# A change to a kernel

A Trainium2 kernel in raw Bass. Each change is traced through the code before it is run; then its result is given, and at the end why.

## The inputs

The reference program's inputs, by name, type and shape:

~~~text
L0_attn_x: float32 [2, 2048, 256]
L0_attn_Wq: float32 [256, 256]
L0_attn_bq: float32 [256]
L0_attn_Wk: float32 [256, 256]
L0_attn_bk: float32 [256]
L0_attn_Wv: float32 [256, 256]
L0_attn_bv: float32 [256]
L0_attn_Wo: float32 [256, 256]
L0_attn_bo: float32 [256]
L0_attn_alpha: float32 []
L0_ffn_w_gate: float32 [704, 256]
L0_ffn_w_up: float32 [704, 256]
L0_ffn_w_down: float32 [256, 704]
L1_attn_Wqkv: float32 [768, 256]
L1_attn_bqkv: float32 [768]
L1_attn_Wout: float32 [256, 256]
L1_attn_bout: float32 [256]
L1_attn_proj: float32 [16, 16, 64]
L1_ffn_router_W: float32 [256, 8]
L1_ffn_router_b: float32 [8]
L1_ffn_ln_g: float32 [8, 256]
L1_ffn_ln_b: float32 [8, 256]
L1_ffn_W1: float32 [8, 256, 1024]
L1_ffn_b1: float32 [8, 1024]
L1_ffn_W2: float32 [8, 1024, 256]
L1_ffn_b2: float32 [8, 256]
~~~

## The kernel

This version passes the check below. Parts that the changes do not touch are left out, as marked.

~~~python
from contextlib import ExitStack
import concourse.bass as bass
from concourse import mybir
ALU = mybir.AluOpType
ACT = mybir.ActivationFunctionType
AX = mybir.AxisListType
F32 = mybir.dt.float32
BF16 = mybir.dt.bfloat16
I32 = mybir.dt.int32
U32 = mybir.dt.uint32
P = 128
B, T, D = 2, 2048, 256
N = B * T
KC = D // P
NT = N // P
# ... lines 16 to 18 left out
PAIRS = B * HP
CH = 512
QB = T // CH
TPC = CH // P
NPART = 3
ROWS = 6 * HD
AUG = 6 * QB
Q_PARTS = (0, 0, 1, 1, 0, 2)
K_PARTS = (0, 1, 0, 1, 2, 0)
RAW, LEFT, RIGHT, KEY = range(4)
OFF = T - P
# ... lines 30 to 36 stand in the diff
        @block.gpsimd
        def _(pool):
            for n, sem in s.items():
                pool.sem_clear(sem)
                if n not in FROM_ZERO:
                    pool.sem_inc(sem, 1)
    return s
def up_to(n):
    return n + 1
def stage_tables(nc, g, a):
    with ExitStack() as ctx:
        s = open_block(nc, ctx, "loaded dist expd ident cdist cexp csplit ctr cev wstored prep", "t_")
# ... lines 49 to 54 left out
        ps = ctx.enter_context(nc.psum_tensor("ps_t", [QB * TB, NPART, P], BF16))
        toep, grow, csc, ident, nalpha, sel = g["toep"], g["grow"], g["csc"], g["ident"], g["nalpha"], g["sel"]
        with nc.Block() as block:
            @block.gpsimd
            def _(pool):
# ... lines 60 to 67 left out
                pool.memset(ident[:], 0.0).then_inc(s["ident"], 1)
                pool.wait_ge(s["ident"], up_to(1))
                pool.affine_select(out=ident[:], in_=ident[:], compare_op=ALU.not_equal, fill=1.0,
                                   base=0, pattern=[[-1, P]], channel_multiplier=1).then_inc(s["ident"], 1)
            @block.vector
            def _(dve):
# ... lines 74 to 77 left out
                dve.tensor_scalar(w4[:], c4[:], -1.0, -CH / 2, ALU.mult, ALU.add).then_inc(s["cdist"], 1)
                dve.wait_ge(s["cdist"], up_to(1))
                dve.scalar_tensor_tensor(wr[:], c4[:], 1.0 - CH / 2, w4[:], ALU.add, ALU.max).then_inc(s["cdist"], 1)
# ... lines 81 to 94 left out
                dve.wait_ge(s["ident"], up_to(2))
                dve.tensor_copy(identb[:], ident[:]).then_inc(s["csplit"], 1)
                for hh in range(2):
                    dve.tensor_tensor(sel[:, hh * (HD + 1):(hh + 1) * (HD + 1)],
                                      ident[:, 32 * hh:32 * hh + HD + 1],
                                      ident[:, 64 + 32 * hh:64 + 32 * hh + HD + 1], ALU.add).then_inc(s["prep"], 1)
# ... lines 101 to 120 left out
            def _(sp):
                sp.dma_start(g["alpha"][:], a["alpha"].partition_broadcast(P)).then_inc(s["loaded"], 16)
# ... lines 123 to 129 left out
def stage_project(nc, g, a):
    with ExitStack() as ctx:
# ... lines 132 to 141 left out
        with nc.Block() as block:
# ... lines 143 to 148 left out
            def _(sp):
                for i, n in enumerate(("WqT", "WkT", "WvT")):
                    sp.dma_start(w[:, i], a[n].rearrange("(c p) n -> p c n", p=P)).then_inc(s["wload"], 16)
                sp.dma_start(bv[:], a["bv"].partition_broadcast(P)).then_inc(s["wload"], 16)
# ... lines 153 to 160 left out
                with sp.Fori(0, B) as b:
# ... lines 162 to 165 left out
                    sp.dma_start(g["vscr"][bass.ds(b * HP, HP)].rearrange("a p n -> p a n"),
                                 vsb[:, bass.ds(b * HP, HP)].rearrange("p a t h d -> p a (t h d)")).then_inc(s["vout"], 16)
# ... lines 168 to 171 left out
            def _(pe):
                pe.wait_ge(s["wload"], up_to(64))
# ... lines 174 to 190 left out
            def _(act):
                for b, qp, par, n in chunks(act):
                    c = n * 2 + par
                    for jt in range(2):
# ... lines 195 to 203 left out
                        for var in (RAW, KEY, LEFT, RIGHT):
                            if var in (LEFT, RIGHT):
                                act.wait_ge(s["scaled"], up_to(c * 4 + 2 * jt + var))
                            act.activation(part[:, jt, var, 0, :], full[:, jt, var, :], ACT.Copy).then_inc(s["hi"], 1)
            @block.gpsimd
            def _(pool):
                for b, qp, par, n in chunks(pool):
                    c = n * 2 + par
                    pool.wait_ge(s["v_ps"], up_to(c * TPC))
                    pool.dma_start(xc[:, par], a["xT"].rearrange("(c p) n -> p c n", p=P)[
                        :, :, bass.ds(b * T + qp * (2 * CH) + par * CH, CH)]).then_inc(s[f"xload{par}"], 16)
# ... lines 215 to 220 left out
            def _(dve):
                dve.wait_ge(s["wload"], up_to(64))
# ... lines 223 to 226 left out
                for b, qp, par, n in chunks(dve):
# ... lines 228 to 243 left out
                    for tt in range(TPC):
                        dve.wait_ge(s["v_ps"], up_to(c * TPC + tt + 1))
                        dst = vsb[:, bass.ds(b * HP, HP), bass.ds(qp * (2 * TPC) + par * TPC + tt, 1), :, 0:HD]
                        dve.tensor_tensor(dst.rearrange("p a o h d -> p (a o) h d"),
                                          pv[:, tt, 0:D].rearrange("p (a h d) -> p a h d", a=HP, h=2),
                                          bv[:].rearrange("p (a h d) -> p a h d", a=HP, h=2),
                                          ALU.add).then_inc(s["v_ev"], 1)
def hold(eng, sem, value, passed, from_zero=False):
    eng.wait_ge(sem, value) if from_zero else eng.wait_ge(sem, up_to(value))
    eng.sem_inc(passed)
class Pair:
    def __init__(self, it, c):
        self.it, self.c, self.par = it, c, c % 2
    def times(self, k):
        return self.it * (2 * k) + self.c * k
    def half(self):
        return self.it + self.c // 2
# ... lines 261 to 322 left out
def stage_attention(nc, g, a):
    with ExitStack() as ctx:
# ... lines 325 to 343 left out
        toep, csc, ident, sel = g["toep"], g["csc"], g["ident"], g["sel"]
# ... lines 345 to 373 left out
        with nc.Block() as block:
            @block.sync
            def _(sp):
# ... lines 377 to 393 left out
                def turned_max(j):
# ... lines 395 to 410 left out
                    sp.dma_start(mb[:, j.par].rearrange("p h t -> p (h t)"),
                                 g["mrow"].rearrange("a p -> (a p)").partition_broadcast(P)).then_inc(s["mbc"], 16)
# ... lines 413 to 437 left out
            def _(pe):
                def body(_, this, nxt):
                    for kind, n, slot, ahead in body_steps(this, nxt):
# ... lines 441 to 446 left out
                        if kind == "tile":
                            hh, rest = divmod(n, TB * QB)
                            qt, kc = divmod(rest, QB)
                            if n == 0:
                                pe.wait_ge(s[f"p1load{whose.par}"], up_to(whose.half() * 384 + 384))
# ... lines 452 to 455 left out
                        elif kind == "turn":
                            pe.wait_ge(s["mred"], up_to(nxt.times(1) + 1))
                            pe.transpose(ps_r[0:2 * TB, bank, 0:P], nm[:], ident[:]).then_inc(s["ring_full"], 1)
                        elif kind == "score":
                            qb, kb, diag = s_unit(n)
                            if n == 0:
                                pe.wait_ge(s[f"p2load{this.par}"], up_to(this.half() * 384 + 384))
                            if n == 1:
                                pe.wait_ge(s[f"mload{this.par}"], up_to(this.half() * 256 + 256))
# ... lines 465 to 475 left out
                        elif kind == "value":
                            qb, kb, diag = e_unit(n)
                            if n == 0:
                                pe.wait_ge(s[f"vload{this.par}"], up_to(this.half() * 16 + 16))
# ... lines 480 to 482 left out
                            for hh in range(2):
                                q = 2 * (n % 2) + hh
                                mm = pe.matmul(ps_o[32 * q:32 * q + VW, qb % 2, :], vp[this.par][:, kb, hh, :],
                                               prob[:, n % RING, hh, :], start=(n % TB < 2), stop=(n % TB >= TB - 2),
                                               skip_group_check=True)
# ... lines 488 to 496 left out
            def _(dve):
                def body(_, this, nxt):
                    for kind, n, slot, ahead in body_steps(this, nxt):
# ... lines 500 to 528 left out
                        elif kind == "sum":
                            if n == 0:
                                dve.wait_ge(s[f"stored{this.par}"], up_to(this.half() * 16))
# ... lines 532 to 534 left out
                            dve.reciprocal(rec[:].unsqueeze(3), got[:, :, :, HD:HD + 1]).then_inc(s["rec"], 1)
# ... lines 536 to 541 left out
            def _(pool):
                def body(_, this, nxt):
# ... lines 544 to 547 left out
                    for k in range(TB):
# ... lines 549 to 551 left out
                        pool.tensor_tensor(tb[:, k % DIAGS], tb[:, k % DIAGS], toep[:, col:col + CH].unsqueeze(1)
                                           .broadcast_to([P, 2, CH]), ALU.mult).then_inc(s["decayed"], 1)
                        pool.wait_ge(s["decayed"], up_to(this.times(TB) + k + 1))
                        pool.tensor_tensor(tb[:, k % DIAGS], tb[:, k % DIAGS], mb[:, this.par, :, qb * CH:(qb + 1) * CH],
                                           ALU.add).then_inc(s["less"], 1)
                walk(body)(pool)
            @block.scalar
            def _(act):
                def body(_, this, nxt):
# ... lines 561 to 563 left out
                    def evacuate(qb):
                        act.wait_ge(s["value"], up_to(this.times(UNITS) + (qb + 1) * TB + PV0))
                        act.wait_ge(s["ring_full"], up_to(first_slot(this) + (slots[qb - 1] + 1 if qb else 0)))
                        act.activation(ot[:], ps_o[:, qb % 2, :], ACT.Copy).then_inc(s["evac"], 1)
                    e_diags = [n for n in range(UNITS) if e_unit(n)[2]]
                    for n in range(UNITS):
                        qb, kb, diag = e_unit(n)
                        if not diag:
                            mine = place_in(EXP_ORDER, n, SCORE_ORDER)
                            if SCORE_ORDER[(mine - 1) % TB] == "d":
# ... lines 574 to 576 left out
                                act.activation(tb[:, k % DIAGS], ps_s[:, (mine - 1) % 2], ACT.Copy).then_inc(s["copied"], 1)
# ... lines 578 to 593 left out
FT = -(-F // P)
# ... lines 595 to 599 left out
def quantize(dve, done, base, x, out, scale, inv, v, m):
# ... lines 601 to 615 left out
    dve.scalar_tensor_tensor(v, v, NUDGE, m, ALU.mult, ALU.add).then_inc(done, 1)
# ... lines 617 to 620 left out
def stage_ffn_weights(nc, g, a):
    with ExitStack() as ctx:
# ... lines 623 to 630 left out
        for kc in range(KC):
# ... lines 632 to 638 left out
        with nc.Block() as block:
# ... lines 640 to 647 left out
            def _(dve):
# ... lines 649 to 654 left out
                for i, group in enumerate(groups):
                    dve.wait_ge(s["tr"], up_to(i + 1))
# ... lines 657 to 666 left out
            def _(pe):
                for i, group in enumerate(groups):
# ... lines 669 to 673 left out
                    mm.then_inc(s["tr"], 1)
# ... lines 675 to 686 left out
def root(act, s, k, mv, rstd, eps):
    act.wait_ge(s["stat"], up_to(k * (2 * TPC) + 2 * TPC))
    act.activation(rstd.unsqueeze(2), mv[:, :, 1:2], ACT.Sqrt, bias=eps).then_inc(s["root"], 1)
def stage_attention_out(nc, g, a):
    with ExitStack() as ctx:
# ... lines 692 to 697 left out
        aT = ctx.enter_context(nc.sbuf_tensor("aT", [P, TPC, KC, P], F32))
# ... lines 699 to 707 left out
        ps_t = ctx.enter_context(nc.psum_tensor("ps_ot", [P, 2, TPC, P], F32))
        ps_y = ctx.enter_context(nc.psum_tensor("ps_oy", [P, TPC, CH], F32))
        ps_q = ctx.enter_context(nc.psum_tensor("ps_oq", [P, 2, TPC, P], F32))
        ident = g["ident"]
        with nc.Block() as block:
# ... lines 713 to 764 left out
            def _(act):
                act.wait_ge(s["eps"], up_to(1))
                def turned(b, qp, par, n, c):
# ... lines 768 to 790 left out
            def _(dve):
                dve.wait_ge(s["w"], up_to(32))
                dve.wait_ge(s["z"], up_to(TPC))
                for b, qp, par, n, c in chunks(dve):
# ... lines 795 to 798 left out
                    for t in range(TPC):
                        dve.wait_ge(s["inv"], up_to(c * (TPC + 1) + t + 1))
                        dve.wait_ge(s["y"], up_to(c * TPC + t + 1))
                        dve.tensor_tensor(z[:, t, :], z[:, t, :], ps_y[:, t, 0:D], ALU.add).then_inc(s["z"], 1)
# ... lines 803 to 820 left out
def stage_ffn(nc, g, a):
    with ExitStack() as ctx:
# ... lines 823 to 830 left out
        hT = ctx.enter_context(nc.sbuf_tensor("hT", [P, 2, FT, P], F32))
# ... lines 832 to 838 left out
        ps_u = [ctx.enter_context(nc.psum_tensor(f"ps_u{i}", [P, 3 * CH], F32)) for i in range(2)]
        ps_t = ctx.enter_context(nc.psum_tensor("ps_ht", [P, FT // 2, P], F32))
        ps_d = ctx.enter_context(nc.psum_tensor("ps_d", [P, CH], F32))
        ident = g["ident"]
        cuts = [(0, CH), (CH, 2 * CH), (2 * CH, 2 * F)]
        with nc.Block() as block:
# ... lines 845 to 855 left out
            def _(pool):
                pool.memset(eps[:], EPS).then_inc(s["eps"], 1)
                pool.memset(st[0:1, 0, 0:1], 0.0).then_inc(s["up"], TPC)
                pool.wait_ge(s["eps"], up_to(1))
                for par, n, c in chunks(pool):
                    hold(pool, s["z"], c * TPC, s["passed"])
                    pool.tensor_copy(x1c[:], g["x1"][:, bass.ds(n * (2 * TPC) + par * TPC, TPC), :]).then_inc(s["x1"], 1)
                    hold(pool, s["norm"], c * TPC + TPC, s["passed"])
                    pool.tensor_copy(g["x1"][:, bass.ds(n * (2 * TPC) + par * TPC, TPC), :], x2c[:]).then_inc(s["eps"], 1)
                pool.wait_ge(s["eps"], up_to(B * QB + 1))
            @block.sync
            def _(sp):
                for par, n, c in chunks(sp):
                    hold(sp, s["up"], c * TPC, s["passed"])
                    sp.dma_start(xs[:, par], g["xqT"][:, :, bass.ds(n * (2 * CH) + par * CH, CH)]).then_inc(s[f"xload{par}"], 16)
            @block.tensor
            def _(pe):
                def up(par, n, t, u):
# ... lines 874 to 877 left out
                    for kc in range(KC):
                        for lo, hi in cuts:
                            mm = pe.matmul(ps_u[t % 2][:, lo:hi], xs[:, par, kc, t * P:(t + 1) * P],
                                           g["wgu"][:, kc, lo:hi], start=(kc == 0), stop=(kc == KC - 1),
                                           skip_group_check=True)
                    mm.then_inc(s["up"], 1)
                def down(t, u):
                    pe.wait_ge(s["q"], up_to(u * QUANT_STEPS + QUANT_STEPS))
                    for half in range(2):
                        if not (isinstance(u, int) and u == 0 and half == 0):
                            pe.wait_ge(s["trev"], up_to(u * 2 + half))
# ... lines 889 to 892 left out
                        mm.then_inc(s["tr"], 1)
                    for f in range(FT):
                        if f % (FT // 2) == 0:
                            pe.wait_ge(s["trev"], up_to(u * 2 + (1 + f // (FT // 2))))
# ... lines 897 to 901 left out
                    mm.then_inc(s["down"], 1)
# ... lines 903 to 909 left out
            def _(act):
                act.wait_ge(s["eps"], up_to(1))
                def turned(t, u):
                    for half in range(2):
                        act.wait_ge(s["tr"], up_to(u * 2 + half + 1))
                        if not (isinstance(u, int) and u < 2):
                            act.wait_ge(s["down"], up_to(u - 1))
# ... lines 917 to 920 left out
                        ins.then_inc(s["trev"], 1)
                for par, n, c in chunks(act):
                    for t, u, last in steps(c):
                        act.wait_ge(s["up"], up_to(u + (1 + TPC)))
                        if not (isinstance(u, int) and u < 2):
                            act.wait_ge(s["h"], up_to(u - 1))
                        act.activation(sg[:, t % 2], ps_u[t % 2][:, 0:F], ACT.Silu).then_inc(s["silu"], 1)
# ... lines 928 to 934 left out
            def _(dve):
                dve.wait_ge(s["up"], up_to(TPC))
                def residual(t, u, c):
# ... lines 938 to 941 left out
                    dve.wait_ge(s["down"], up_to(u + 1))
                    dve.tensor_tensor(z[:, t, :], ps_d[:, 0:D], x1c[:, t, :], ALU.add).then_inc(s["z"], 1)
# ... lines 944 to 947 left out
                for par, n, c in chunks(dve):
                    for t, u, last in steps(c):
# ... lines 950 to 952 left out
                        dve.tensor_tensor(h[:], sg[:, t % 2], ps_u[t % 2][:, F:2 * F], ALU.mult).then_inc(s["h"], 1)
                        dve.wait_ge(s["h"], up_to(u + 1))
                        if not (isinstance(u, int) and u < 2):
                            dve.wait_ge(s["tr"], up_to(u * 2 - 2))
# ... lines 957 to 960 left out
E = 8
SLOT_TILES = 2 * NT + E
# ... lines 963 to 984 left out
def stage_linear_attention(nc, g, a):
    with ExitStack() as ctx:
        s = open_block(nc, ctx, "setup set2 w load0 load1 full readA readV score mask out ot state den inv2 ao zb "
                       "stat root inv norm eps stored zero zeroed passed", "l_")
        sb = lambda n, sh, dt=F32: ctx.enter_context(nc.sbuf_tensor("l_" + n, sh, dt))
# ... lines 990 to 1010 left out
        aT = sb("aT", [P, KC, CH])
# ... lines 1012 to 1020 left out
        ident = g["ident"]
# ... lines 1022 to 1025 left out
        before = [sum(1 for *_, e in items[:n] if e == w) for n, (*_, w) in enumerate(items)]
# ... lines 1027 to 1035 left out
        with nc.Block() as block:
# ... lines 1037 to 1058 left out
            def _(sp):
# ... lines 1060 to 1063 left out
                sp.dma_start(bv[:], a["bqkv"][4 * P:6 * P].partition_broadcast(P)).then_inc(s["w"], 16)
                sp.dma_start(bo[:], a["bout"].partition_broadcast(P)).then_inc(s["w"], 16)
# ... lines 1066 to 1070 left out
        with nc.Block() as block:
# ... lines 1072 to 1079 left out
            def _(pool):
# ... lines 1081 to 1083 left out
                for b, qp, par, n, c in chunks(pool):
# ... lines 1085 to 1087 left out
                    for i in range(each):
                        at = bass.ds(n * (2 * each * width) + (par * each + i) * width, width)
                        pool.dma_start(rows[:, at], zero[:]).then_inc(s["zeroed"], 16)
                pool.wait_ge(s["zeroed"], 16 * ZERO_PARTS)
            @block.tensor
            def _(pe):
                for b, qp, par, n, c in chunks(pe):
# ... lines 1095 to 1145 left out
                    def outputs(t, grp):
# ... lines 1147 to 1158 left out
                        for i in range(HG):
                            h = head_of(grp, i)
                            lo = M * (h % 2)
                            mm = pe.matmul(ps_o[32 * i:32 * i + VW, grp % 2, grp // 2 * P:(grp // 2 + 1) * P],
                                           state[lo:lo + M, h // 2, (h % 2) * VW:(h % 2 + 1) * VW],
                                           pq[lo:lo + M, h // 2, t * P:(t + 1) * P], start=False, stop=True,
                                           skip_group_check=True)
# ... lines 1166 to 1201 left out
            def _(act):
                for b, qp, par, n, c in chunks(act):
                    full = reader(act, c)
                    for kc in range(KC):
                        act.activation(xT[:, kc, :], full("xT", kc), ACT.Copy).then_inc(s["readA"], 1)
# ... lines 1207 to 1215 left out
                    for t in range(TPC):
# ... lines 1217 to 1219 left out
                        act.activation(ot[:].rearrange("p (g r) n -> p r g n", r=2),
                                       ps_o[:, :, 0:2 * P].rearrange("p r (g n) -> p r g n", n=P), ACT.Copy).then_inc(s["ot"], 1)
                    act.activation(aT[:, 0, :], full("aT", 0), ACT.Copy).then_inc(s["readA"], 1)
                    root(act, s, c, mv, rstd[:], eps[:, 0:1])
            @block.vector
            def _(dve):
                with dve.Fori(0, B) as b:
                    dve.wait_ge(s["out"], up_to(b * (QB * NG * TPC)))
                    dve.memset(state[:], 0.0).then_inc(s["state"], 1)
                    with dve.Fori(0, QB // 2) as qp:
                        for par in range(2):
# ... lines 1231 to 1233 left out
                            for i in range(2):
                                dve.tensor_tensor(v[:, 2 * i:2 * i + 2, :, 0:HD],
                                                  full("v", i).rearrange("p (t h d) -> p t h d", t=2, h=H),
                                                  bv[:].rearrange("p (h d) -> p h d", h=H).unsqueeze(1)
                                                  .broadcast_to([P, 2, H, HD]), ALU.add).then_inc(s["readV"], 1)
# ... lines 1239 to 1249 left out
                            for t in range(TPC):
# ... lines 1251 to 1262 left out
                                dve.tensor_tensor(state[:].rearrange("p h n -> p (h n)"), state[:].rearrange("p h n -> p (h n)"),
                                                  full("delta", t), ALU.add).then_inc(s["readV"], 1)
                                got = full("sel", t)[:, 0:NG * SEL].rearrange("p (h d) -> p h d", d=HD + 1)
                                dve.wait_ge(s["ao"], up_to(c * TPC + t))
                                dve.tensor_scalar(den[:, 0].unsqueeze(2), got[:, :, HD:HD + 1], 1e-6, None, ALU.add).then_inc(s["den"], 1)
# ... lines 1268 to 1276 left out
                            dve.tensor_copy(aT[:, 1, :], full("aT", 1)).then_inc(s["readV"], 1)
                            dve.wait_ge(s["zb"], up_to(c + 2))
                            for i in range(2):
                                dve.tensor_tensor(z[:, 2 * i:2 * i + 2], z[:, 2 * i:2 * i + 2],
                                                  full("w", i).rearrange("p (t d) -> p t d", t=2), ALU.add).then_inc(s["readV"], 1)
# ... lines 1282 to 1284 left out
FF = 4 * D
FK = FF // P
BIG = 3.0e38
def stage_router(nc, g, a):
    with ExitStack() as ctx:
        s = open_block(nc, ctx, "w load0 load1 x3out tr ev lg logit stat root inv norm eps xout0 xout1 passed", "r_")
        sb = lambda n, sh, dt=F32: ctx.enter_context(nc.sbuf_tensor("r_" + n, sh, dt))
# ... lines 1292 to 1302 left out
        ident = g["ident"]
# ... lines 1304 to 1309 left out
        with nc.Block() as block:
            @block.gpsimd
            def _(pool):
                pool.memset(eps[:], EPS).then_inc(s["eps"], 1)
                for par, n, c in chunks(pool):
# ... lines 1315 to 1317 left out
                    pool.dma_start(x[:, par], g["x1"][:, bass.ds(n * (2 * TPC) + par * TPC, TPC), :]).then_inc(s[f"load{par}"], 16)
            @block.sync
            def _(sp):
                sp.dma_start(rw[:], a["router_W"].rearrange("(c p) e -> p c e", p=P)).then_inc(s["w"], 16)
                sp.dma_start(rb[:], a["router_b"].partition_broadcast(P)).then_inc(s["w"], 16)
                sp.dma_start(g["x3d"], g["x1"][:]).then_inc(s["x3out"], 16)
                sp.wait_ge(s["w"], up_to(32))
                for par, n, c in chunks(sp):
                    hold(sp, s["norm"], c * TPC + TPC, s["passed"])
                    sp.dma_start(g["xhd"][:, bass.ds(n * (2 * TPC) + par * TPC, TPC), :], xh[:, par]).then_inc(s[f"xout{par}"], 16)
# ... lines 1328 to 1331 left out
            def _(pe):
                pe.wait_ge(s["w"], up_to(32))
                for par, n, c in chunks(pe):
                    pe.wait_ge(s[f"load{par}"], n * 16 + 16)
                    pe.wait_ge(s["ev"], up_to(c * 2))
                    for kc in range(KC):
                        for t in range(TPC):
                            mm = pe.transpose(ps_x[:, kc, t * P:(t + 1) * P], x[:, par, t, kc * P:(kc + 1) * P], ident[:])
                        mm.then_inc(s["tr"], 1)
# ... lines 1341 to 1348 left out
            def _(act):
                act.wait_ge(s["eps"], up_to(1))
                for par, n, c in chunks(act):
                    act.wait_ge(s["lg"], up_to(c))
                    for kc in range(KC):
                        act.wait_ge(s["tr"], up_to(c * 2 + kc + 1))
                        act.activation(xT[:, kc, :], ps_x[:, kc], ACT.Copy).then_inc(s["ev"], 1)
                    root(act, s, c, mv, rstd[:], eps[:, 0:1])
            @block.vector
            def _(dve):
                dve.wait_ge(s["w"], up_to(32))
                for par, n, c in chunks(dve):
# ... lines 1361 to 1365 left out
                    dve.tensor_tensor(g["logit"][:, bass.ds(n * (2 * TPC) + par * TPC, TPC), :],
                                      ps_l[:, 0:TPC * E].rearrange("p (t e) -> p t e", e=E),
                                      rb[:].unsqueeze(1).broadcast_to([P, TPC, E]), ALU.add).then_inc(s["logit"], 1)
# ... lines 1369 to 1382 left out
def stage_slots(nc, g, a):
    with ExitStack() as ctx:
        s = open_block(nc, ctx, "tables tri diff exp mask count step", "k_")
        sb = lambda n, sh, dt=F32: ctx.enter_context(nc.sbuf_tensor("k_" + n, sh, dt))
# ... lines 1387 to 1406 left out
        with nc.Block() as block:
# ... lines 1408 to 1423 left out
            def _(pe):
# ... lines 1425 to 1428 left out
                pe.matmul(ps[:, 1, 0:NT * E], ones[:], rows, start=True, stop=True).then_inc(s["count"], 1)
            @block.vector
            def _(dve):
# ... lines 1432 to 1441 left out
                dve.tensor_tensor(mask[:], oh[0][:], oh[1][:], ALU.add).then_inc(s["mask"], 1)
# ... lines 1443 to 1451 left out
                for i in range(NT.bit_length() - 1):
# ... lines 1453 to 1455 left out
                    step(dve.tensor_tensor(dst[:, k:NT], src[:, k:NT], src[:, 0:NT - k], ALU.add))
                    src, k = dst, 2 * k
                step(dve.tensor_scalar(pad[:], src[:, NT - 1], float(P - 1), None, ALU.add))
# ... lines 1459 to 1462 left out
                for i in range(E.bit_length() - 1):
# ... lines 1464 to 1466 left out
                    step(dve.tensor_tensor(dst[:, k:E], last[:, k:E], last[:, 0:E - k], ALU.add))
# ... lines 1468 to 1470 left out
                step(dve.tensor_tensor(slot[:], slot[:], got(0), ALU.add))
                step(dve.tensor_tensor(slot[:], slot[:], base[:].unsqueeze(1).broadcast_to([P, NT, E]), ALU.add))
                for i in range(2):
                    step(dve.tensor_tensor(l2[:], slot[:], oh[i][:], ALU.mult))
                    step(dve.tensor_reduce(t[:], l2[:], AX.X, ALU.add))
                    step(dve.tensor_copy(g["place"][:, :, i], t[:]))
                step(dve.tensor_tensor(edge[:], edge[:], last[:].unsqueeze(1).broadcast_to([P, SLOT_TILES + AHEAD, E]),
                                       ALU.is_ge))
                step(dve.tensor_reduce(owner[:], edge[:], AX.X, ALU.add))
                step(dve.tensor_scalar(owner[:], owner[:], float(E - 1), None, ALU.min))
                step(dve.tensor_copy(g["owner"][:], owner[:]))
def stage_scatter(nc, g, a, w):
    with ExitStack() as ctx:
        s = open_block(nc, ctx, "w load0 load1 put0 put1 ready eps passed", "s_")
        sb = lambda n, sh, dt=F32: ctx.enter_context(nc.sbuf_tensor("s_" + n, sh, dt))
        xh = sb("xh", [P, 2, TPC, D])
        place = [sb(f"place{i}", [P, TPC, 2], U32) for i in range(2)]
        with nc.Block() as block:
            @block.sync
            def _(sp):
# ... lines 1491 to 1504 stand in the diff
                    if not isinstance(n, int):
                        hold(pool, s[f"put{par}"], n * (16 * 2 * TPC), s["passed"], from_zero=True)
                    pool.tensor_copy(place[par][:], g["place"][:, bass.ds(n * (2 * TPC) + par * TPC, TPC), :])\
                        .then_inc(s["ready"], 1)
                    hold(pool, s["ready"], n * 2 + (par + 1), s["passed"])
                    hold(pool, s[f"load{par}"], n * 16 + 16, s["passed"], from_zero=True)
                    for t in range(TPC):
                        for i in range(2):
                            slot = bass.IndirectOffsetOnAxis(ap=place[par][:, t, i:i + 1], axis=0)
                            pool.indirect_dma_start(out=g["slots"], out_offset=slot, in_=xh[:, par, t, :], in_offset=None)\
                                .then_inc(s[f"put{par}"], 16)
# ... lines 1516 to 1520 left out
                for par in range(2):
                    pool.wait_ge(s[f"put{par}"], 16 * TPC * B * QB)
            @block.scalar
            def _(act):
                with act.Fori(1, B * QB // 2) as n:
                    for par in range(2):
                        act.wait_ge(s[f"put{par}"], n * (16 * 2 * TPC))
                        act.dma_start(xh[:, par], g["xhd"][:, bass.ds(n * (2 * TPC) + par * TPC, TPC), :])\
                           .then_inc(s[f"load{par}"], 16)
                for par in range(2):
# ... lines 1531 to 1551 stand in the diff
            def times(self, k, plus=0):
                return self.n * (2 * k) + (self.c * k + plus)
            def half(self, k):
                return self.n * k + self.c // 2 * k
        def expert(eng, tile):
            return eng.value_load(g["owner"][0:1, bass.ds(tile.times(1), 1)], min_val=0, max_val=E - 1)
        of = lambda t, e: t[:, bass.ds(e, 1)].rearrange("p a n -> p (a n)")
        def walk(eng, start, body):
            start()
            with eng.Fori(0, SLOT_TILES // 2) as n:
                for c in range(2):
                    body(Tile(n, c), Tile(n, c + 1), Tile(n, c + 2))
# ... lines 1564 to 1579 stand in the diff
                    hold(sp, s["y"], this.times(1, 1), s["passed"])
                    sp.dma_start(g["yslots"][bass.ds(this.times(P), P), :], y[:, this.par]).then_inc(s[f"store{this.par}"], 16)
                walk(sp, lambda: [load(Tile(0, c)) for c in range(2)], body)
# ... lines 1583 to 1588 stand in the diff
                    pe.wait_ge(s[f"load{tile.par}"], tile.half(16) + 16)
                    if not (isinstance(tile.n, int) and tile.c == 0):
                        pe.wait_ge(s["affine"], up_to(tile.times(KC)))
                    for kc in range(KC):
# ... lines 1593 to 1607 stand in the diff
                    up(Tile(0, 0))
# ... lines 1609 to 1629 stand in the diff
                walk(pe, start, body)
            @block.scalar
# ... lines 1632 to 1645 stand in the diff
            def _(dve):
                def affine(tile):
                    e = expert(dve, tile)
                    dve.wait_ge(s["turned"], up_to(tile.times(1, 1)))
                    if not (isinstance(tile.n, int) and tile.c == 0):
                        dve.wait_ge(s["up"], up_to(tile.times(1)))
                    for kc in range(KC):
                        dve.tensor_scalar(hT[:, kc, :], ps_x[:, kc * P:(kc + 1) * P],
                                          of(w["ln_g"], e)[:, kc:kc + 1], of(w["ln_b"], e)[:, kc:kc + 1],
                                          ALU.mult, ALU.add).then_inc(s["affine"], 1)
                def bias(tile):
# ... lines 1657 to 1663 stand in the diff
                    affine(Tile(0, 1))
                def body(this, one, two):
# ... lines 1666 to 1672 stand in the diff
def stage_combine(nc, g, a):
    with ExitStack() as ctx:
        s = open_block(nc, ctx, "load0 load1 ready get0 get1 res acc stat root inv norm eps out passed", "c_")
        sb = lambda n, sh, dt=F32: ctx.enter_context(nc.sbuf_tensor("c_" + n, sh, dt))
        eps = sb("eps", [P, 1])
        x = sb("x", [P, 2, TPC, D])
        gt = sb("gt", [P, 2, 2, TPC])
        place = [sb(f"place{i}", [P, TPC, 2], U32) for i in range(2)]
        y = sb("y", [P, 2, 2, TPC, D])
        acc = sb("acc", [P, TPC, D])
        z = sb("z", [P, TPC, D])
# ... lines 1684 to 1697 left out
        with nc.Block() as block:
            @block.sync
            def _(sp):
                for par, n, c in chunks(sp):
                    hold(sp, s["norm"], c * TPC + TPC, s["passed"])
                    sp.dma_start(a["out"][bass.ds(n * (2 * CH) + par * CH, CH), :].rearrange("(t p) d -> p t d", p=P),
# ... lines 1704 to 1706 left out
            def _(pool):
                for par, n, c in chunks(pool):
# ... lines 1709 to 1711 left out
                    at = bass.ds(n * (2 * TPC) + par * TPC, TPC)
                    pool.dma_start(x[:, par], g["x3d"][:, at, :]).then_inc(s[f"load{par}"], 16)
                    pool.dma_start(gt[:, par], g["gate"][:, :, at]).then_inc(s[f"load{par}"], 16)
                    hold(pool, s["ready"], c + 1, s["passed"])
                    for t in range(TPC):
                        for i in range(2):
                            pool.indirect_dma_start(out=y[:, par, i, t, :], out_offset=None, in_=g["yslots"],
                                                    in_offset=bass.IndirectOffsetOnAxis(ap=place[par][:, t, i:i + 1], axis=0))\
# ... lines 1720 to 1725 left out
            def _(dve):
                for par, n, c in chunks(dve):
                    dve.wait_ge(s[f"load{par}"], n * 32 + 32)
                    dve.wait_ge(s[f"get{par}"], n * (16 * 2 * TPC) + 16 * 2 * TPC)
                    for i in range(2):
                        dve.tensor_tensor(y[:, par, i], y[:, par, i], x[:, par], ALU.add).then_inc(s["res"], 1)
                    dve.wait_ge(s["norm"], up_to(c * TPC))
                    for i in range(2):
                        dve.wait_ge(s["res"], up_to(c * 2 + 2 + i + 1))
                        for t in range(TPC):
                            if i:
                                dve.wait_ge(s["acc"], up_to(c * (2 * TPC) + 2 * TPC + t + 1))
                            dve.scalar_tensor_tensor(acc[:, t, :], y[:, par, i, t, :], gt[:, par, i, t:t + 1],
                                                     acc[:, t, :] if i else x[:, par, t, :], ALU.mult, ALU.add)\
                               .then_inc(s["acc"], 1)
                    hold(dve, s["acc"], c * (2 * TPC) + 4 * TPC, s["passed"])
                    hold(dve, s["out"], c * 16, s["passed"])
                    normalize(dve, s, c, acc, z, st, mv, rstd[:])
                    dve.wait_ge(s["norm"], up_to(c * TPC + TPC))
# ... lines 1745 to 1751 stand in the diff
def post_ln_stack(nc, inputs, out):
    a = dict(inputs, out=out)
    with ExitStack() as ctx:
        g = {}
        def sbuf(where, name, shape, dt=F32):
            g[name] = where.enter_context(nc.sbuf_tensor(name, shape, dt))
        def dram(name, shape, dt=F32):
            g[name] = nc.dram_tensor(name + "_scratch", shape, dt, kind="Internal").ap()
        dram("scr", [PAIRS, 4, NPART, 2 * HD, T], BF16)
        dram("w6", [6, QB, T], BF16)
        dram("vscr", [PAIRS, P, TB * 2 * VW])
# ... lines 1763 to 1768 left out
        dram("yslots", [SLOT_TILES * P, D])
        sbuf(ctx, "ident", [P, P])
# ... lines 1771 to 1782 left out
        sbuf(ctx, "logit", [P, NT, E])
# ... lines 1784 to 1829 left out
~~~

## The check

Each version is built for the chip and then run in the instruction-level simulator with its race detector on. The run must end, and the outputs must be finite and agree with the reference within bounds. A version can fail by a data race, a semaphore race, a deadlock, NaN or inf, wrong values, a read of memory that it has not written, or a refusal by the build. The simulator fills memory that was never written with NaN and refuses most reads of bytes that still belong to an earlier tile. The race detector takes semaphore waits and drains, with what follows from them, as order. Queue order serves between TensorE's matmuls and transposes, except in the row-tile case below; on another engine it does not order a compute instruction's write after an earlier compute instruction's read, whatever the distance. It also counts as data races, when nothing orders them, two engines on one PSUM bank and 32-partition quadrant, reads included; two matmuls from different row tiles of one tiling mode into one bank and quadrant; and two Pool instructions in which different Q7 cores both read or both write the same 16 partitions, the cores being counted from each operand's start partition. A wait on an engine's compute instruction covers its earlier compute instructions. Most reads of SBUF or PSUM bytes last written under another tensor's name are refused, padding included.

## Change 1, to the kernel above

~~~diff
--- before.py
+++ after.py
@@ -30,7 +30,7 @@
 TOEP = OFF + T
 TINY = 1e-30
 VW = 32
-FROM_ZERO = ("xload0", "xload1", "load0", "load1", "zeroed", "put0", "put1", "get0", "get1")
+FROM_ZERO = ("xload0", "xload1", "load0", "load1", "zeroed", "put0", "put1", "get0", "get1", "wload0", "wload1")
 def open_block(nc, ctx, sems, prefix):
     s = {n: ctx.enter_context(nc.semaphore(prefix + n)) for n in sems.split()}
     with nc.Block() as block:
@@ -1491,14 +1491,12 @@
                 for par in range(2):
                     sp.dma_start(xh[:, par], g["xhd"][:, par * TPC:(par + 1) * TPC, :]).then_inc(s[f"load{par}"], 16)
                 for e in range(E):
-                    sp.dma_start(w["w1"][:, e], a["W1"][e].rearrange("(c p) f -> p c f", p=P)).then_inc(s["w"], 16)
                     sp.dma_start(w["w2"][:, e], a["W2"][e].rearrange("(c p) n -> p c n", p=P)).then_inc(s["w"], 16)
-                    for n in ("ln_g", "ln_b"):
+                    for n in ("ln_g", "ln_b", "b1"):
                         sp.dma_start(w[n][:, e], a[n][e].rearrange("(c p) -> p c", p=P),
                                      allow_slow_non_contiguous=True).then_inc(s["w"], 16)
-                    for n in ("b1", "b2"):
-                        sp.dma_start(w[n][:, e], a[n][e].partition_broadcast(P)).then_inc(s["w"], 16)
-                sp.wait_ge(s["w"], up_to(16 * 6 * E))
+                    sp.dma_start(w["b2"][:, e], a["b2"][e].partition_broadcast(P)).then_inc(s["w"], 16)
+                sp.wait_ge(s["w"], up_to(16 * 5 * E))
             @block.gpsimd
             def _(pool):
                 def scatter(n, par):
@@ -1531,21 +1529,19 @@
                     act.wait_ge(s[f"load{par}"], 16 * B * QB // 2)
 def stage_experts(nc, g, a, w):
     with ExitStack() as ctx:
-        s = open_block(nc, ctx, "load0 load1 turned affine up biased act tr trev down y store0 store1 passed", "e_")
+        s = open_block(nc, ctx, "load0 load1 wload0 wload1 turned affine up biased act down y store0 store1 passed", "e_")
         sb = lambda n, sh, dt=F32: ctx.enter_context(nc.sbuf_tensor("e_" + n, sh, dt))
         xs = sb("xs", [P, 2, D])
         hT = sb("hT", [P, KC, P])
-        u = sb("u", [P, 2, FF])
-        h = sb("h", [P, 2, FF])
-        aT = sb("aT", [P, FK, P])
+        w1 = sb("w1", [P, 2, KC, FF])
+        u = sb("u", [P, 2, FK, P])
+        aT = sb("aT", [P, 2, FK, P])
         y = sb("y", [P, 2, D])
         ps_x = ctx.enter_context(nc.psum_tensor("ps_ex", [P, CH], F32))
-        ps_u = ctx.enter_context(nc.psum_tensor("ps_eu", [P, 2, FF], F32))
-        ps_t = ctx.enter_context(nc.psum_tensor("ps_et", [P, 2, CH], F32))
+        ps_u = ctx.enter_context(nc.psum_tensor("ps_eu", [P, 2, FK, P], F32))
         ps_d = ctx.enter_context(nc.psum_tensor("ps_ed", [P, CH], F32))
         ident = g["ident"]
-        HALF = FK // 2
-        UP0, FREE0 = 1, 2
+        UP0 = 1
         class Tile:
             def __init__(self, n, c):
                 self.n, self.c, self.par = n, c, c % 2
@@ -1564,16 +1560,20 @@
         with nc.Block() as block:
             @block.gpsimd
             def _(pool):
-                pool.memset(h[0:1, 0, 0:1], 0.0).then_inc(s["biased"], UP0)
-                pool.memset(h[0:1, 0, 1:2], 0.0).then_inc(s["act"], UP0)
-                pool.memset(h[0:1, 0, 2:3], 0.0).then_inc(s["tr"], FREE0)
-                pool.memset(h[0:1, 0, 3:4], 0.0).then_inc(s["trev"], FREE0)
+                pool.memset(aT[0:1, 0, 0, 0:1], 0.0).then_inc(s["biased"], UP0)
+                pool.memset(aT[0:1, 0, 0, 1:2], 0.0).then_inc(s["act"], UP0)
+                pool.memset(aT[0:1, 0, 0, 2:3], 0.0).then_inc(s["down"], UP0)
         with nc.Block() as block:
             @block.sync
             def _(sp):
                 def load(tile):
                     if not isinstance(tile.n, int):
                         hold(sp, s["turned"], tile.times(1, -1), s["passed"])
+                    e = expert(sp, tile)
+                    if not isinstance(tile.n, int):
+                        hold(sp, s["up"], tile.times(1, -1), s["passed"])
+                    sp.dma_start(w1[:, tile.par].unsqueeze(1), a["W1"][bass.ds(e, 1)].rearrange("a (c p) f -> p a c f", p=P))\
+                      .then_inc(s[f"wload{tile.par}"], 16)
                     sp.dma_start(xs[:, tile.par], g["slots"][bass.ds(tile.times(P), P), :]).then_inc(s[f"load{tile.par}"], 16)
                 def body(this, one, two):
                     load(two)
@@ -1583,6 +1583,7 @@
                 for par in range(2):
                     sp.wait_ge(s[f"store{par}"], up_to(16 * SLOT_TILES // 2))
                     sp.wait_ge(s[f"load{par}"], 16 * (SLOT_TILES // 2 + 1))
+                    sp.wait_ge(s[f"wload{par}"], 16 * (SLOT_TILES // 2 + 1))
             @block.tensor
             def _(pe):
                 def turn(tile):
@@ -1593,15 +1594,13 @@
                         mm = pe.transpose(ps_x[:, kc * P:(kc + 1) * P], xs[:, tile.par, kc * P:(kc + 1) * P], ident[:])
                     mm.then_inc(s["turned"], 1)
                 def up(tile):
-                    e = expert(pe, tile)
                     pe.wait_ge(s["affine"], up_to(tile.times(KC, KC)))
+                    pe.wait_ge(s[f"wload{tile.par}"], tile.half(16) + 16)
                     pe.wait_ge(s["biased"], up_to(tile.times(1, UP0 - 1)))
-                    for kc in range(KC):
-                        for half in range(2):
-                            mm = pe.matmul(ps_u[:, tile.par, half * CH:(half + 1) * CH], hT[:, kc, :],
-                                           w["w1"][:, bass.ds(e, 1), kc, half * CH:(half + 1) * CH]
-                                           .rearrange("p a f -> p (a f)"), start=(kc == 0), stop=(kc == KC - 1),
-                                           skip_group_check=True)
+                    for f in range(FK):
+                        for kc in range(KC):
+                            mm = pe.matmul(ps_u[:, tile.par, f, :], w1[:, tile.par, kc, f * P:(f + 1) * P], hT[:, kc, :],
+                                           start=(kc == 0), stop=(kc == KC - 1), skip_group_check=True)
                     mm.then_inc(s["up"], 1)
                 def start():
                     turn(Tile(0, 0))
@@ -1609,21 +1608,12 @@
                     turn(Tile(0, 1))
                 def body(this, one, two):
                     up(one)
-                    for half in range(2):
-                        if half == 0:
-                            pe.wait_ge(s["act"], up_to(this.times(1, UP0 + 1)))
-                        pe.wait_ge(s["trev"], up_to(this.times(2, half - 1 + FREE0)))
-                        for j in range(HALF):
-                            f = half * HALF + j
-                            mm = pe.transpose(ps_t[:, half, j * P:(j + 1) * P], h[:, this.par, f * P:(f + 1) * P], ident[:])
-                        mm.then_inc(s["tr"], 1)
                     turn(two)
                     e = expert(pe, this)
                     pe.wait_ge(s["y"], up_to(this.times(1)))
+                    pe.wait_ge(s["act"], up_to(this.times(1, UP0 + 1)))
                     for f in range(FK):
-                        if f % HALF == 0:
-                            pe.wait_ge(s["trev"], up_to(this.times(2, f // HALF + 1 + FREE0)))
-                        mm = pe.matmul(ps_d[:, 0:D], aT[:, f, :],
+                        mm = pe.matmul(ps_d[:, 0:D], aT[:, this.par, f, :],
                                        w["w2"][:, bass.ds(e, 1), f, :].rearrange("p a n -> p (a n)"),
                                        start=(f == 0), stop=(f == FK - 1))
                     mm.then_inc(s["down"], 1)
@@ -1632,14 +1622,9 @@
             def _(act):
                 def gelu(tile):
                     act.wait_ge(s["biased"], up_to(tile.times(1, UP0 + 1)))
-                    act.wait_ge(s["tr"], up_to(tile.times(2, FREE0 - 2)))
-                    act.activation(h[:, tile.par], u[:, tile.par], ACT.Gelu).then_inc(s["act"], 1)
+                    act.wait_ge(s["down"], up_to(tile.times(1, UP0 - 1)))
+                    act.activation(aT[:, tile.par], u[:, tile.par], ACT.Gelu).then_inc(s["act"], 1)
                 def body(this, one, two):
-                    for half in range(2):
-                        act.wait_ge(s["tr"], up_to(this.times(2, half + 1 + FREE0)))
-                        act.wait_ge(s["down"], up_to(this.times(1)))
-                        act.activation(aT[:, half * HALF:(half + 1) * HALF, :].rearrange("p f n -> p (f n)"),
-                                       ps_t[:, half], ACT.Copy).then_inc(s["trev"], 1)
                     gelu(one)
                 walk(act, lambda: gelu(Tile(0, 0)), body)
             @block.vector
@@ -1657,7 +1642,8 @@
                     e = expert(dve, tile)
                     dve.wait_ge(s["up"], up_to(tile.times(1, 1)))
                     dve.wait_ge(s["act"], up_to(tile.times(1, UP0 - 1)))
-                    dve.tensor_tensor(u[:, tile.par], ps_u[:, tile.par], of(w["b1"], e), ALU.add).then_inc(s["biased"], 1)
+                    dve.tensor_tensor(u[:, tile.par], ps_u[:, tile.par], of(w["b1"], e).unsqueeze(2).broadcast_to([P, FK, P]),
+                                      ALU.add).then_inc(s["biased"], 1)
                 def start():
                     affine(Tile(0, 0))
                     bias(Tile(0, 0))
@@ -1666,7 +1652,7 @@
                     bias(one)
                     affine(two)
                     e = expert(dve, this)
-                    dve.wait_ge(s["down"], up_to(this.times(1, 1)))
+                    dve.wait_ge(s["down"], up_to(this.times(1, UP0 + 1)))
                     dve.wait_ge(s[f"store{this.par}"], up_to(this.half(16)))
                     dve.tensor_tensor(y[:, this.par], ps_d[:, 0:D], of(w["b2"], e), ALU.add).then_inc(s["y"], 1)
                 walk(dve, start, body)
@@ -1745,7 +1731,7 @@
 def stage_moe(nc, g, a):
     with ExitStack() as ctx:
         w = {n: ctx.enter_context(nc.sbuf_tensor("moe_" + n, [P, E] + sh, F32)) for n, sh in (
-            ("w1", [KC, FF]), ("w2", [FK, D]), ("b1", [FF]), ("b2", [D]), ("ln_g", [KC]), ("ln_b", [KC]))}
+            ("w2", [FK, D]), ("b1", [FK]), ("b2", [D]), ("ln_g", [KC]), ("ln_b", [KC]))}
         stage_scatter(nc, g, a, w)
         stage_experts(nc, g, a, w)
     stage_combine(nc, g, a)
~~~

### Trace

1. The hunks in order.
   - `FROM_ZERO` gains `wload0`, `wload1`.
   - `stage_scatter` drops the W1 load. `b1` now loads as `(c p) -> p c`, `b2` stays a broadcast, and the wait becomes `16 * 5 * E`.
   - `stage_experts` semaphores lose `tr`, `trev` and gain `wload0/1`. SBUF loses `h`, gains `w1 [P,2,KC,FF]`, and `u` and `aT` become `[P,2,FK,P]`. PSUM loses `ps_t`, and `ps_u` is reshaped.
   - The Pool seeds now write `aT` and prime `biased`, `act`, `down`.
   - `sp` reads the expert number, waits on `up`, and loads `w1`. Final waits on `wload` are added.
   - PE `up` is turned round (weights stationary), the h transposes go, and down reads `aT[:, this.par]`.
   - ACT Gelu writes `aT` directly and waits on `down`; the PSUM evacuation goes.
   - DVE `bias` adds a per-partition `b1`, and its `down` wait shifts by `UP0`.
   - `stage_moe` drops `w1` and shrinks `b1` to `[FK]`.

2. Scatter count. Per expert: w2, ln_g, ln_b, b1, b2, five DMAs of 16. With E = 8 that is 640, and `up_to(16 * 5 * E)` is 641 from the base of 1. FF = 1024 and FK = 8, so `b1` lands as [128, 8], matching `w["b1"][:, e]`. Every expert is written before the wait passes.

3. Space. The resident w1 took 8·2·1024·4 = 64 KiB per partition and b1 32 KiB; b1 is now 256 bytes. New w1 is 16 KiB, `h` (8 KiB) goes, `aT` grows by 4 KiB, so SBUF shrinks. PSUM: ps_x 1 bank, ps_u 2·8·128·4 = 8 KiB = 4 banks, ps_d 1 bank: six of eight.

4. Layout. `matmul(ps_u[:, par, f, :], w1[:, par, kc, f*P:(f+1)*P], hT[:, kc, :])` contracts over the D chunk kc and gives out[m, n] = sum of w1[k, f·128+m]·hT[k, n]: features on partitions, tokens on columns. W1 arrives by `"a (c p) f -> p a c f"`, so partition p of chunk c is row c·128+p, the order `hT` has. `b1[p, f]` is feature f·128+p, which fits. Down uses `aT[:, par, f, :]` as lhsT with w2 chunk f in the same `(c p)` order, so the output is tokens by D. The removed transposes are no longer needed.

5. Can the four f groups in one bank damage each other through `start`? Each group is 512 bytes, so f = 0..3 share a bank. The Trainium skill's PSUM page says a `first_mm` clears the bits of the whole bank, not the data. The loop has f outside and kc inside, so group 0 has had kc = 0 and kc = 1 before group 1's start. No group is open when another starts, and finished sums stay. All are full-array matmuls from partition 0, hence no differing row tiles.

6. `ps_u` reuse. `biased` starts at 1, plus 1 from Pool, so 2. `up(t)` waits for `up_to(t)` = t+1, which is t-1 biases, tiles 0..t-2. For t = 0 it wants 1, for t = 2 it wants 3 (bias 0), for t = 72 it wants 73 (biases through 70). Parities occupy separate bank pairs, so PE on t+1 and DVE on t do not meet. ACT now touches no PSUM in this stage.

7. `w1` reuse. Load of tile t ≥ 2 holds on `up` ≥ `up_to(t-1)` = t. `up` starts at 1, so ups 0..t-2 are complete, and up(t-2) is the last reader of that parity. At t = 2: value 2, up(0). At t = 73: value 73, up(71). The matmul carrying the increment is the last of its tile, and a wait covers its predecessors.

8. `wload` counts. PE waits `tile.half(16) + 16`. Tile 0 and tile 1: 16. Tile 2 reached as Tile(0,2): 16+16 = 32. Tile 72 as Tile(35,2): 560+16+16 = 592. Loads per parity are 1+36 = 37, so 592, equal to the final waits. Could the 16s of tile t and t+2 mix on one semaphore? Load t+2 is issued only after up(t), which comes after PE's wait for load t, so only one is in flight per semaphore. The names are in `FROM_ZERO`, so the unshifted wait is right. The final `sp` waits cover tile 73, which no `up` consumes.

9. The new `value_load` on `sp`. Indices are 0, 1, then up to Tile(35,3) = 73. DVE's `affine(two)` already reads owner 73, so the column exists. The owner is clamped to E-1 and was written in an earlier stage. The DMA uses it on a DRAM side, destination `[P,1,KC,FF]` against source `[P,1,KC,FF]`, FP32 both sides. The last dim is contiguous, 4 KiB runs, 256 of them, far under the descriptor limit.

10. Gelu and `aT`. `act` starts at 2, `down` at 2. `gelu(t)` waits `biased` ≥ t+3, which is bias t, and `down` ≥ t+1, which is downs 0..t-2; that frees `aT[par]`. PE down(t) waits `act` ≥ t+3, gelu t. DVE waits `down` ≥ t+3, down t, so its shift agrees with the priming. `bias(t)` waits `act` ≥ t+1, gelus through t-2, freeing `u[par]`. Tile 72 as a middle-to-last check: gelu wants `down` 73, reached after down(70).

11. Do the Pool seeds race with gelu(0)? They stand in their own `nc.Block`, and gelu(0) comes in the following one. `biased` ≥ 3 also needs the first seed. The seeds sit on partition 0 of distinct elements, one Q7 core, and gelu rewrites all of `aT[:, 0]`. `aT[:, 1]` is wholly written by gelu(1) before down(1).

12. Cycle search. PE start: turn 0, up 0, turn 1. Body t: up(t+1), turn(t+2), down(t). DVE: bias(t+1), affine(t+2), y(t). ACT: gelu(t+1), wanting down(t-1) from PE's previous body. `sp`: load(t+2), wanting turn(t+1) and up(t), both from the previous body or start, then y(t). turn(t+2) needs load(t+2) and affine(t+1), both reachable. `ps_d`: down(t) waits `y` ≥ t+1, y(t-1). No wait points forward to its own successor.

13. Removed waits. The `tr`/`trev` waits guarded `h`, `ps_t` and old `aT`; steps 6 and 10 give each remaining buffer its replacement. `bias` reads PSUM and SBUF, one PSUM input, with a step-0 broadcast last dim of `[P, FK, P]`; the output is FP32 SBUF.

14. Weighing. No fault stands. The riskiest access is the `sp` refill of `w1[:, tile.par]` under PE's reads, closed by `hold(sp, s["up"], tile.times(1, -1), s["passed"])`. Left over is whether the builder takes the register-indexed W1 load on `sp`; nothing printed speaks against it. The version should pass.

Verdict before the run: it passes the check (chance of passing: 89 in 100).

### Result

The version passed the check. It also gave the right result on a Trainium2 chip.

## Why change 1 passed

A near version was refused by the build:

~~~text
AssertionError: a register-held lhsT / LDWEIGHTS address is not supported with float32 operands
  line 1615, in _: walk(pe, start, body)
  line 1556, in walk: start()
  line 1602, in start: up(Tile(0, 0))
  line 1596, in up: mm = pe.matmul(ps_u[:, tile.par, f, :], w["w1"][:, bass.ds(e, 1), kc, f * P:(f + 1) * P]
~~~

From that version to this one (the hunks that bear on the fault; 5 others are left out):

~~~diff
--- before.py
+++ after.py
@@ -1531,8 +1530,9 @@
 def stage_experts(nc, g, a, w):
     with ExitStack() as ctx:
-        s = open_block(nc, ctx, "load0 load1 turned affine up biased act down y store0 store1 passed", "e_")
+        s = open_block(nc, ctx, "load0 load1 wload0 wload1 turned affine up biased act down y store0 store1 passed", "e_")
         sb = lambda n, sh, dt=F32: ctx.enter_context(nc.sbuf_tensor("e_" + n, sh, dt))
         xs = sb("xs", [P, 2, D])
         hT = sb("hT", [P, KC, P])
+        w1 = sb("w1", [P, 2, KC, FF])
         u = sb("u", [P, 2, FK, P])
         aT = sb("aT", [P, 2, FK, P])
@@ -1570,4 +1570,9 @@
                     if not isinstance(tile.n, int):
                         hold(sp, s["turned"], tile.times(1, -1), s["passed"])
+                    e = expert(sp, tile)
+                    if not isinstance(tile.n, int):
+                        hold(sp, s["up"], tile.times(1, -1), s["passed"])
+                    sp.dma_start(w1[:, tile.par].unsqueeze(1), a["W1"][bass.ds(e, 1)].rearrange("a (c p) f -> p a c f", p=P))\
+                      .then_inc(s[f"wload{tile.par}"], 16)
                     sp.dma_start(xs[:, tile.par], g["slots"][bass.ds(tile.times(P), P), :]).then_inc(s[f"load{tile.par}"], 16)
                 def body(this, one, two):
@@ -1589,12 +1595,11 @@
                     mm.then_inc(s["turned"], 1)
                 def up(tile):
-                    e = expert(pe, tile)
                     pe.wait_ge(s["affine"], up_to(tile.times(KC, KC)))
+                    pe.wait_ge(s[f"wload{tile.par}"], tile.half(16) + 16)
                     pe.wait_ge(s["biased"], up_to(tile.times(1, UP0 - 1)))
                     for f in range(FK):
                         for kc in range(KC):
-                            mm = pe.matmul(ps_u[:, tile.par, f, :], w["w1"][:, bass.ds(e, 1), kc, f * P:(f + 1) * P]
-                                           .rearrange("p a f -> p (a f)"), hT[:, kc, :], start=(kc == 0), stop=(kc == KC - 1),
-                                           skip_group_check=True)
+                            mm = pe.matmul(ps_u[:, tile.par, f, :], w1[:, tile.par, kc, f * P:(f + 1) * P], hT[:, kc, :],
+                                           start=(kc == 0), stop=(kc == KC - 1), skip_group_check=True)
                     mm.then_inc(s["up"], 1)
                 def start():
~~~

The easiest break was the operand swap in `up`. In the earlier kernel the expert's W1 slice was the moving operand and `hT` the stationary one. Now W1 is stationary. The near version kept it as `w["w1"][:, bass.ds(e, 1), kc, f * P:(f + 1) * P]`, whose address depends on the register `e`, and the build refused it: "a register-held lhsT / LDWEIGHTS address is not supported with float32 operands". The message names that matmul, and the rule comes from the message.

This version passes `w1[:, tile.par, kc, f * P:(f + 1) * P]`. `tile.par` is `c % 2` over Python integers, so the address is fixed. The register is moved to the DRAM side of the load, `a["W1"][bass.ds(e, 1)]`. The down matmul keeps a register-held `w["w2"]`, but as moving operand; its stationary `aT[:, this.par, f, :]` is fixed.

The new buffer then needs ordering. Refill of tile t waits for `up` to reach t, that is base 1 plus ups 0 to t-2. PE waits `tile.half(16) + 16` on a semaphore per parity, with one load in flight on each. Inside a bank, `kc` is the inner loop, so each group closes before the next `start`, which by the Trainium skill's PSUM page clears bits and keeps data. Removing either ordering was not run.

The trace in hindsight. Steps 7 and 8 carry the ordering, steps 4 and 5 the values; their counts stand. Step 12 is false in "wanting turn(t+1) and up(t)": `tile.times(1, -1)` for tile t+2 gives t+1, `up_to` makes t+2, and from base 1 that is t+1 turns, tiles 0 to t, so `turn(t)`. The cycle search still holds. The trace never asked whether the new stationary operand may have a register-held address, the point on which the near version was refused; steps 4 and 7 show only layout and reuse. The doubt in step 14 about the register-indexed W1 load on `sp` is settled by the pass, and the chip run gave the right result.

To carry over. When a matmul's operands are swapped in a float32 kernel, check whether the new stationary operand's address comes from a register; if it is staged through a fixed two-slot buffer, count the refill wait against the last matmul that reads the slot.
